# Recurrent-mixing block, then top-6-of-64 mixture of experts with shared expert

A Trainium2 kernel in Tile, and a series of changes to it. Each change is traced through the code, then its result is given.

The first half normalises the tokens, forms gated complex pairs on TensorE, VectorE and ScalarE, and scans them by doubling on VectorE in `mix` tiles. Routing then ranks each token per expert with matmuls in PSUM, and 48 indirect DMAs scatter token rows into `xs_d`, 1,024 rows per expert. The expert loop runs over 32 groups of two experts in three stages, `turn`, `up` and `turn_h` with `down`. Weights rotate through `wpool` and `wpool2`, and `collect` adds results by accumulating DMA into three DRAM sums. Experts with more than 128 tokens are finished by `further` and `single`, once inside the loop and then in a dynamic loop. Tile releases, tracked accesses and explicit edges from every scatter order the work.

## The reference

~~~python
import numpy as np
import jax
import jax.numpy as jnp
def _softmax(x, axis=-1):
    return jax.nn.softmax(x, axis=axis)
def _gelu(x):
    return jax.nn.gelu(x, approximate=True)
def _silu(x):
    return jax.nn.silu(x)
def _sigmoid(x):
    return jax.nn.sigmoid(x)
def _layernorm(x, axis=-1, eps=1e-05):
    m = jnp.mean(x, axis=axis, keepdims=True)
    v = jnp.var(x, axis=axis, keepdims=True)
    return (x - m) / jnp.sqrt(v + eps)
def _scatter_add(tgt, idx, src, axis=0):
    return tgt.at[idx].add(src)
def _segment_sum(src, seg, n):
    return jax.ops.segment_sum(src, seg, n)
kernel_name = 'mk_sandwich_d1_jaxref_r8_67650f'
def setup_inputs(seed: int=0):
    np.random.seed(seed)
    _w = jnp.asarray
    def _L0_attn_setup():
        import jax, jax.numpy as jnp
        import numpy as np
        B, T, C = (4, 512, 256)
        key = jax.random.key(seed)
        k0, k1, k2, k3 = jax.random.split(key, 4)
        s = 0.02
        x = jax.random.normal(k0, (B, T, C), jnp.float32)
        W_act = jax.random.normal(k1, (C, 2 * C), jnp.float32) * s
        W_val = jax.random.normal(k2, (C, C), jnp.float32) * s
        W_rec = jax.random.normal(k3, (C, 2 * C), jnp.float32) * s
        return {'x': x, 'W_act': W_act, 'W_val': W_val, 'W_rec': W_rec}
    _L0_attn_in = _L0_attn_setup()
    def _L0_ffn_setup():
        import jax, jax.numpy as jnp
        import numpy as np
        B, S, H = (2, 64, 256)
        E, I, K = (64, 176, 6)
        NS = 2
        SH_I = I * NS
        key = jax.random.key(seed)
        ks = jax.random.split(key, 6)
        s = 0.02
        return {'hidden_states': jax.random.normal(ks[0], (B, S, H), jnp.float32), 'gate_w': jax.random.normal(ks[1], (E, H), jnp.float32) * s, 'experts_w1': jax.random.normal(ks[2], (E, I, H), jnp.float32) * s, 'experts_w2': jax.random.normal(ks[3], (E, H, I), jnp.float32) * s, 'shared_gate_up': jax.random.normal(ks[4], (2 * SH_I, H), jnp.float32) * s, 'shared_down': jax.random.normal(ks[5], (H, SH_I), jnp.float32) * s}
    _L0_ffn_in = _L0_ffn_setup()
    _d = {'L0_attn_x': _L0_attn_in['x'], 'L0_attn_W_act': _L0_attn_in['W_act'], 'L0_attn_W_val': _L0_attn_in['W_val'], 'L0_attn_W_rec': _L0_attn_in['W_rec'], 'L0_ffn_gate_w': _L0_ffn_in['gate_w'], 'L0_ffn_experts_w1': _L0_ffn_in['experts_w1'], 'L0_ffn_experts_w2': _L0_ffn_in['experts_w2'], 'L0_ffn_shared_gate_up': _L0_ffn_in['shared_gate_up'], 'L0_ffn_shared_down': _L0_ffn_in['shared_down']}
    _x0 = _d['L0_attn_x']
    _d['L0_attn_x'] = jax.random.normal(jax.random.fold_in(jax.random.key(seed), 1), (2, 512, 256), dtype=_x0.dtype)
    del _x0
    return _d
def reference(L0_attn_x, L0_attn_W_act, L0_attn_W_val, L0_attn_W_rec, L0_ffn_gate_w, L0_ffn_experts_w1, L0_ffn_experts_w2, L0_ffn_shared_gate_up, L0_ffn_shared_down):
    def _L0_attn_ref(x, W_act, W_val, W_rec):
        import jax, jax.numpy as jnp
        import numpy as np
        B, T, C = (4, 512, 256)
        Bx, Tx, Cx = x.shape
        shifted = jnp.concatenate([jnp.zeros_like(x[:, :1]), x[:, :-1]], axis=1)
        ct = jnp.concatenate([shifted, x], axis=-1)
        xv = jax.nn.sigmoid(jax.nn.relu(jnp.einsum('btk,ck->btc', ct, W_act)))
        z = xv.reshape(Bx, Tx, Cx // 2, 2)
        re, im = (z[..., 0], z[..., 1])
        mag = jnp.sqrt(re * re + im * im)
        m = jax.lax.cummax(mag, axis=1)
        re, im = (re / m, im / m)
        def cmul(a, b):
            ar, ai = a
            br, bi = b
            return (ar * br - ai * bi, ar * bi + ai * br)
        re_p, im_p = jax.lax.associative_scan(cmul, (re, im), axis=1)
        kv = jnp.stack([re_p, im_p], axis=-1).reshape(Bx, Tx, Cx)
        r = jax.nn.sigmoid(jax.nn.relu(jnp.einsum('btk,ck->btc', ct, W_rec)))
        return jnp.einsum('btk,ck->btc', kv, W_val) * r ** 4
    def _L0_ffn_ref(hidden_states, gate_w, experts_w1, experts_w2, shared_gate_up, shared_down):
        import jax, jax.numpy as jnp
        import numpy as np
        B, S, H = (2, 64, 256)
        E, I, K = (64, 176, 6)
        NS = 2
        SH_I = I * NS
        orig_shape = hidden_states.shape
        x = hidden_states.reshape(-1, orig_shape[-1])
        router_logits = x @ gate_w.T
        probs = jax.nn.softmax(router_logits, axis=-1)
        topk_w, topk_idx = jax.lax.top_k(probs, K)
        topk_w = topk_w / jnp.sum(topk_w, axis=-1, keepdims=True)
        combine = jnp.sum(jax.nn.one_hot(topk_idx, E, dtype=x.dtype) * topk_w[..., None], axis=1)
        h = jax.nn.silu(jnp.einsum('th,eih->tei', x, experts_w1))
        y = jnp.einsum('tei,ehi->teh', h, experts_w2)
        routed_out = jnp.einsum('teh,te->th', y, combine)
        gu = x @ shared_gate_up.T
        g, u = jnp.split(gu, 2, axis=-1)
        shared_out = jax.nn.silu(g) * u @ shared_down.T
        return (routed_out + shared_out).reshape(orig_shape)
    x = L0_attn_x
    x = x + _layernorm(_L0_attn_ref(_layernorm(x, axis=-1), L0_attn_W_act, L0_attn_W_val, L0_attn_W_rec), axis=-1)
    x = x + _layernorm(_L0_ffn_ref(_layernorm(x, axis=-1), L0_ffn_gate_w, L0_ffn_experts_w1, L0_ffn_experts_w2, L0_ffn_shared_gate_up, L0_ffn_shared_down), axis=-1)
    return x
_drawn_inputs = setup_inputs
def setup_inputs(seed=0):
    import zlib
    import numpy as np
    out = dict(_drawn_inputs(seed))
    spreads = {}
    factors = {}
    for name, (base, spread) in spreads.items():
        noise = np.random.default_rng([zlib.crc32(name.encode()), seed]).standard_normal(out[name].shape)
        drawn = base * np.exp(spread * noise) if base else spread * noise
        out[name] = jnp.asarray(drawn.astype(out[name].dtype))
    for name, factor in factors.items():
        out[name] = (out[name] * factor).astype(out[name].dtype)
    return out
~~~

## The kernel

This version passes the check below.

~~~python
from contextlib import ExitStack
import concourse.bass as bass
import concourse.tile as tile
from concourse import mybir
from concourse.bass import ts
from concourse.masks import make_identity
from concourse._compat import with_exitstack
F32 = mybir.dt.float32
BF16 = mybir.dt.bfloat16
I32 = mybir.dt.int32
U32 = mybir.dt.uint32
AF = mybir.ActivationFunctionType
ALU = mybir.AluOpType
AX = mybir.AxisListType
P = 128
B, T, C = 2, 512, 256
NT = B * T
NTT = NT // P
TPB = T // P
KC = C // P
E, I, TOPK = 64, 176, 6
IB = I - P
SH = 352
EPS = 1e-5
SH_CHUNKS = [(0, 128), (128, 128), (256, 96)]
CAP = NT
NOV = NT * TOPK // P
FLOAT = 1
G = 2
NG = E // G
ID = C + E
ROW = ID + 1
WROW = 2 * I + C
NACC = 3
SEL = 131072.0
MAGIC = 12582912.0
NEG = -3.0e38
GONE = -3.3e38
FAR = 1048576.0
SYNC = mybir.DependencyInfo(mybir.DependencyClass.Sync, mybir.DependencyReason.DATA)
@with_exitstack
def block_kernel(ctx: ExitStack, tc, x, w_act, w_rec, w_val, gate, wa, wb, wb_one, sh_gu, sh_dn, out):
    nc = tc.nc
    const = ctx.enter_context(tc.tile_pool(name="const", bufs=1))
    data = ctx.enter_context(tc.tile_pool(name="data", bufs=1))
    stat = ctx.enter_context(tc.tile_pool(name="stat", bufs=4))
    work = ctx.enter_context(tc.tile_pool(name="work", bufs=2))
    FIRST, SECOND = 9, 2
    wpool = ctx.enter_context(tc.tile_pool(name="wpool", bufs=FIRST))
    dram = ctx.enter_context(tc.tile_pool(name="dram", bufs=1, space=bass.MemoryType.DRAM))
    ps = ctx.enter_context(tc.tile_pool(name="ps", bufs=7, space=bass.MemoryType.PSUM))
    mix_stack = ExitStack()
    mix = mix_stack.enter_context(tc.tile_pool(name="mix", bufs=1))
    x_sb = data.tile([P, NTT, C], F32, name="x_sb")
    for b in range(B):
        nc.sync.dma_start(x_sb[:, ts(b, TPB), :], x[b].rearrange("(i p) c -> p i c", p=P))
    w_act_sb = mix.tile([P, 4, C], F32, name="w_act_sb")
    nc.sync.dma_start(w_act_sb, w_act.rearrange("(k p) c -> p k c", p=P))
    w_rec_sb = mix.tile([P, 4, C], F32, name="w_rec_sb")
    nc.sync.dma_start(w_rec_sb, w_rec.rearrange("(k p) c -> p k c", p=P))
    w_val_sb = mix.tile([P, 2, C], F32, name="w_val_sb")
    nc.sync.dma_start(w_val_sb, w_val.rearrange("r p c -> p r c"))
    gate_sb = const.tile([P, KC, E], F32, name="gate_sb")
    nc.sync.dma_start(gate_sb, gate.rearrange("(k p) e -> p k e", p=P))
    sh_gu_sb = const.tile([P, KC, 2 * SH], F32, name="sh_gu_sb")
    nc.sync.dma_start(sh_gu_sb, sh_gu.rearrange("(k p) j -> p k j", p=P))
    sh_dn_sb = const.tile([P, len(SH_CHUNKS), C], F32, name="sh_dn_sb")
    for j, (o, n) in enumerate(SH_CHUNKS):
        nc.sync.dma_start(sh_dn_sb[:n, j, :], sh_dn[o : o + n, :])
    weights = {}
    def load_weights(g, pool):
        wa_sb = pool.tile([P, G, WROW], F32, tag="wa", name="wa_sb")
        nc.sync.dma_start(wa_sb, wa[g * G : (g + 1) * G].rearrange("g p r -> p g r"))
        wb_sb = pool.tile([G * IB, G, C], F32, tag="wb", name="wb_sb")
        nc.sync.dma_start(wb_sb, wb[g])
        weights[g] = (wa_sb, wb_sb)
    ident = const.tile([P, P], F32, name="ident")
    make_identity(nc, ident)
    eps_sb = const.tile([P, 1], F32, name="eps_sb")
    nc.gpsimd.memset(eps_sb, EPS)
    upper = const.tile([P, P], BF16, name="upper")
    nc.gpsimd.memset(upper, 1.0)
    nc.gpsimd.affine_select(
        out=upper, in_=upper, compare_op=ALU.is_ge, fill=0.0, base=0, pattern=[[1, P]],
        channel_multiplier=-1,
    )
    ones = const.tile([P, P], BF16, name="ones")
    nc.gpsimd.memset(ones, 1.0)
    big = const.tile([P, P], BF16, name="big")
    nc.gpsimd.memset(big, 0.0)
    nc.gpsimd.affine_select(
        out=big, in_=big, compare_op=ALU.not_equal, fill=SEL, base=0, pattern=[[-1, P]],
        channel_multiplier=1,
    )
    iota_i = const.tile([P, P], I32, name="iota_i")
    nc.gpsimd.iota(iota_i, pattern=[[1, P]], base=0, channel_multiplier=0)
    iota_f = const.tile([P, P], F32, name="iota_f")
    nc.gpsimd.tensor_copy(iota_f, iota_i)
    part_i = const.tile([P, 1], I32, name="part_i")
    nc.gpsimd.iota(part_i, pattern=[[0, 1]], base=0, channel_multiplier=1)
    part_f = const.tile([P, 1], F32, name="part_f")
    nc.gpsimd.tensor_copy(part_f, part_i)
    where = const.tile([P, NTT, 2], BF16, name="where")
    nc.gpsimd.tensor_scalar(where[:, :, 0], iota_f[:, :NTT], 1.0, None, ALU.add)
    nc.gpsimd.tensor_copy(where[:, :, 1], part_f.to_broadcast([P, NTT]))
    ecap = const.tile([P, TPB, E], BF16, name="ecap")
    nc.gpsimd.memset(ecap, 0.0)
    for i in range(TPB):
        nc.gpsimd.tensor_scalar(ecap[0:1, i, :], iota_f[0:1, :E], float(CAP), None, ALU.mult)
    blank = const.tile([P, ROW], F32, name="blank")
    nc.gpsimd.memset(blank[:, :ID], 0.0)
    nc.gpsimd.iota(blank[:, ID:].bitcast(I32), pattern=[[0, 1]], base=NT, channel_multiplier=1)
    xs_d = dram.tile([E * CAP, ROW], F32, name="xs_d")
    xs_v = xs_d.rearrange("(e r) c -> r e c", e=E)
    for e in range(0, E, 16):
        nc.sync.dma_start(xs_v[:P, e : e + 16, :], blank.unsqueeze(1).to_broadcast([P, 16, ROW]))
    tok_d = dram.tile([NT, ROW], F32, name="tok_d")
    tok_v = tok_d.rearrange("(i p) c -> p i c", p=P)
    sums = []
    for a in range(NACC):
        s_d = dram.tile([NT + P, C], F32, name=f"sum{a}")
        nc.sync.dma_start(
            s_d.rearrange("(i p) c -> p i c", p=P), blank[:, :C].unsqueeze(1).to_broadcast([P, NTT + 1, C])
        )
        sums.append(s_d)
    for g in range(FIRST):
        load_weights(g, wpool)
    tok = data.tile([P, NTT, ROW], F32, name="tok")
    for i in range(NTT):
        nc.gpsimd.iota(tok[:, i, ID:].bitcast(I32), pattern=[[0, 1]], base=i * P, channel_multiplier=1)
    def layernorm(dst, src, n):
        mv = stat.tile([P, TPB, 2], F32, tag="mv", name="mv")
        for i in range(n):
            st = stat.tile([P, 6], F32, tag="st", name="st")
            nc.vector.bn_stats(st, src[:, i, :])
            nc.vector.bn_aggr(mv[:, i, :], st)
        sd = stat.tile([P, TPB], F32, tag="sd", name="sd")
        nc.scalar.activation(sd[:, :n], mv[:, :n, 1], AF.Sqrt, bias=eps_sb)
        rstd = stat.tile([P, TPB], F32, tag="rstd", name="rstd")
        nc.vector.reciprocal(rstd[:, :n], sd[:, :n])
        for i in range(n):
            nc.vector.tensor_scalar(
                dst[:, i, :], src[:, i, :], mv[:, i, 0:1], rstd[:, i : i + 1], ALU.subtract, ALU.mult
            )
    def to_channel_major(dst_of, src):
        for k in range(KC):
            pt = ps.tile([P, T], F32, tag="ps", name="pt")
            for i in range(TPB):
                nc.tensor.transpose(pt[:, ts(i, P)], src[:, i, ts(k, P)], ident)
            nc.vector.tensor_copy(dst_of(k), pt)
    xnT = mix.tile([P, KC, B, T + 1], F32, name="xnT")
    nc.gpsimd.memset(xnT[:, :, :, 0:1], 0.0)
    for b in range(B):
        xn = work.tile([P, TPB, C], F32, tag="tok", name="xn", bufs=2)
        layernorm(xn, x_sb[:, ts(b, TPB), :], TPB)
        to_channel_major(lambda k: xnT[:, k, b, 1 : T + 1], xn)
    z = mix.tile([P, 2, B, T], F32, name="z")
    for b in range(B):
        for ri in range(2):
            pz = ps.tile([P, T], F32, tag="ps", name="pz")
            for kk in range(4):
                o = kk // KC
                nc.tensor.matmul(
                    pz,
                    w_act_sb[:, kk, ts(ri, P)],
                    xnT[:, kk % KC, b, o : o + T],
                    start=(kk == 0),
                    stop=(kk == 3),
                )
            nc.vector.tensor_scalar_max(z[:, ri, b, :], pz, 0.0)
        nc.scalar.activation(z[:, :, b, :], z[:, :, b, :], AF.Sigmoid)
    r4 = mix.tile([P, NTT, C], F32, name="r4")
    for i in range(0, NTT, 2):
        pr = ps.tile([P, 2, C], F32, tag="ps", name="pr")
        for j in range(2):
            b, t0 = (i + j) // TPB, ((i + j) % TPB) * P
            for kk in range(4):
                o = t0 + kk // KC
                nc.tensor.matmul(
                    pr[:, j, :],
                    xnT[:, kk % KC, b, o : o + P],
                    w_rec_sb[:, kk, :],
                    start=(kk == 0),
                    stop=(kk == 3),
                )
        rr = r4[:, i : i + 2, :]
        nc.vector.tensor_scalar_max(rr, pr, 0.0)
        nc.scalar.activation(rr, rr, AF.Sigmoid)
        nc.scalar.activation(rr, rr, AF.Square)
        nc.scalar.activation(rr, rr, AF.Square)
    t1 = mix.tile([P, NT], F32, name="t1")
    mm = mix.tile([P, NT], F32, name="mm")
    cm = mix.tile([P, NT], F32, name="cm")
    rm = mix.tile([P, NT], F32, name="rm")
    zf = z.rearrange("p r b t -> p r (b t)")
    for b in range(B):
        s = ts(b, T)
        nc.vector.tensor_mul(mm[:, s], zf[:, 0, s], zf[:, 0, s])
        nc.gpsimd.tensor_mul(t1[:, s], zf[:, 1, s], zf[:, 1, s])
        nc.vector.tensor_add(mm[:, s], mm[:, s], t1[:, s])
        nc.vector.tensor_tensor_scan(cm[:, s], mm[:, s], mm[:, s], 0.0, ALU.max, ALU.max)
        nc.scalar.activation(mm[:, s], cm[:, s], AF.Sqrt)
        nc.vector.reciprocal(rm[:, s], mm[:, s])
        nc.vector.tensor_mul(mm[:, s], rm[:, s], rm[:, s])
        nc.vector.tensor_mul(mm[:, s], mm[:, s], cm[:, s])
        nc.vector.tensor_scalar(mm[:, s], mm[:, s], -0.5, 1.5, ALU.mult, ALU.add)
        nc.vector.tensor_mul(rm[:, s], rm[:, s], mm[:, s])
        for ri in range(2):
            nc.vector.tensor_mul(zf[:, ri, s], zf[:, ri, s], rm[:, s])
    for d in range(T.bit_length() - 1):
        h = 1 << d
        n = NT // (2 * h)
        zb = zf.rearrange("p r (n w h) -> p r n w h", w=2, h=h)
        up = zb[:, :, :, 1, :]
        m1 = mix.tile([P, 2, n, h], F32, tag="m1", name="m1", bufs=2)
        m2 = mix.tile([P, 2, n, h], F32, tag="m2", name="m2", bufs=2)
        for ri, m in ((0, m1), (1, m2)):
            last = zb[:, ri, :, 0, h - 1 : h]
            for rj in range(2):
                nc.vector.tensor_mul(m[:, rj], up[:, rj], last.to_broadcast([P, n, h]))
        nc.vector.tensor_sub(up[:, 0], m1[:, 0], m2[:, 1])
        nc.vector.tensor_add(up[:, 1], m1[:, 1], m2[:, 0])
    x1 = data.tile([P, NTT, C], F32, name="x1")
    x2T = data.tile([P, KC, NT], F32, name="x2T")
    hsh = data.tile([P, len(SH_CHUNKS), NT], F32, name="hsh")
    sel = data.tile([P, NTT, E], BF16, name="sel")
    lg = data.tile([P, NTT, E + 10], F32, name="lg")
    nc.gpsimd.memset(lg[:, :, E : E + 2], NEG)
    rank = data.tile([P, NTT, E], F32, name="rank")
    slot_i = data.tile([P, NTT, TOPK], I32, name="slot_i")
    cnt = ps.tile([P, E], F32, tag="cnt", name="cnt", bufs=1)
    ysh_v = sums[0].rearrange("(i p) c -> p i c", p=P)
    scatters = []
    def shared_up(j, b):
        o, n = SH_CHUNKS[j]
        pg = ps.tile([P, T], F32, tag="ps", name="pg")
        pu = ps.tile([P, T], F32, tag="ps", name="pu")
        for pp, off in ((pg, o), (pu, SH + o)):
            for k in range(KC):
                nc.tensor.matmul(
                    pp[:n, :],
                    sh_gu_sb[:, k, off : off + n],
                    x2T[:, k, ts(b, T)],
                    start=(k == 0),
                    stop=(k == KC - 1),
                )
        hT = hsh[:, j, ts(b, T)]
        nc.scalar.activation(hT[:n, :], pg[:n, :], AF.Silu)
        nc.vector.tensor_mul(hT[:n, :], hT[:n, :], pu[:n, :])
    def shared_down(b):
        ysh = work.tile([P, TPB, C], F32, tag="tok", name="ysh", bufs=2)
        for i in range(0, TPB, 2):
            psh = ps.tile([P, 2, C], F32, tag="ps", name="psh")
            for u in range(2):
                for j, (o, n) in enumerate(SH_CHUNKS):
                    nc.tensor.matmul(
                        psh[:, u, :],
                        hsh[:n, j, ts(b * TPB + i + u, P)],
                        sh_dn_sb[:n, j, :],
                        start=(j == 0),
                        stop=(j == len(SH_CHUNKS) - 1),
                    )
            nc.scalar.copy(ysh[:, i : i + 2, :], psh)
        nc.sync.dma_start(ysh_v[:, ts(b, TPB), :], ysh)
    for b in range(B):
        bt = ts(b, TPB)
        y = work.tile([P, TPB, C], F32, tag="tok", name="y", bufs=2)
        for i in range(0, TPB, 2):
            pv = ps.tile([P, 2, C], F32, tag="ps", name="pv")
            for j in range(2):
                for ri in range(2):
                    nc.tensor.matmul(
                        pv[:, j, :],
                        z[:, ri, b, ts(i + j, P)],
                        w_val_sb[:, ri, :],
                        start=(ri == 0),
                        stop=(ri == 1),
                    )
            nc.vector.tensor_mul(y[:, i : i + 2, :], pv, r4[:, b * TPB + i : b * TPB + i + 2, :])
        x1b = x1[:, bt, :]
        layernorm(y, y, TPB)
        nc.vector.tensor_add(x1b, x_sb[:, bt, :], y)
        x2 = tok[:, bt, :C]
        layernorm(x2, x1b, TPB)
        to_channel_major(lambda k: x2T[:, k, ts(b, T)], x2)
        pl = ps.tile([P, TPB, E], F32, tag="ps", name="pl")
        for i in range(TPB):
            for k in range(KC):
                nc.tensor.matmul(
                    pl[:, i, :],
                    x2T[:, k, ts(b * TPB + i, P)],
                    gate_sb[:, k, :],
                    start=(k == 0),
                    stop=(k == KC - 1),
                )
        lb = lg[:, bt, :]
        nc.vector.tensor_copy(lb[:, :, :E], pl)
        for i in range(TPB):
            nc.vector.max(lb[:, i, E + 2 :], lb[:, i, :E])
        nc.vector.memset(lb[:, :, E + 8 :], NEG)
        rest = work.tile([P, TPB, E + 2], F32, tag="rest", name="rest", bufs=2)
        for i in range(TPB):
            nc.vector.match_replace(rest[:, i, :], lb[:, i, E + 2 :], lb[:, i, : E + 2], GONE)
        selb = sel[:, bt, :]
        nc.vector.tensor_scalar(selb, rest[:, :, :E], (NEG + GONE) / 2, None, ALU.is_lt)
        ex = work.tile([P, TPB, E + 8], F32, tag="ex", name="ex", bufs=2)
        nc.vector.tensor_tensor(
            ex, lb[:, :, : E + 8], lb[:, :, E + 2 : E + 3].to_broadcast([P, TPB, E + 8]), ALU.subtract
        )
        nc.scalar.activation(ex, ex, AF.Exp)
        code = ps.tile([P, TPB, E], F32, tag="ps", name="code")
        nc.tensor.matmul(code, upper, selb, start=True, stop=False)
        for j in range(b * TPB):
            nc.tensor.matmul(
                code, ones, sel[:, j : j + 1, :].to_broadcast([P, TPB, E]), start=False, stop=False
            )
        for j in range(TPB - 1):
            nc.tensor.matmul(
                code[:, j + 1 :, :],
                ones,
                sel[:, b * TPB + j : b * TPB + j + 1, :].to_broadcast([P, TPB - 1 - j, E]),
                start=False,
                stop=False,
            )
        nc.tensor.matmul(code, ones, ecap, start=False, stop=False)
        nc.tensor.matmul(code, big, selb, start=False, stop=True)
        for j in range(TPB):
            first, last = b == 0 and j == 0, b == B - 1 and j == TPB - 1
            nc.tensor.matmul(cnt, ones, sel[:, b * TPB + j, :], start=first, stop=last)
        nc.scalar.copy(rank[:, bt, :], code)
        slot = stat.tile([P, TPB, 8], F32, tag="slot", name="slot", bufs=2)
        for i in range(TPB):
            nc.vector.max(slot[:, i, :], code[:, i, :])
        nc.vector.tensor_scalar(slot_i[:, bt, :], slot[:, :, :TOPK], -(SEL + 1.0), None, ALU.add)
        tsum = stat.tile([P, TPB], F32, tag="tsum", name="tsum")
        nc.vector.tensor_reduce(tsum, ex[:, :, E + 2 :], AX.X, ALU.add)
        nc.vector.reciprocal(tsum, tsum)
        nc.vector.tensor_mul(tok[:, bt, C:ID], ex[:, :, :E], tsum.unsqueeze(2).to_broadcast([P, TPB, E]))
        nc.sync.dma_start(tok_v[:, bt, :], tok[:, bt, :])
        for i in range(b * TPB, (b + 1) * TPB):
            for k in range(TOPK):
                ins = nc.gpsimd.indirect_dma_start(
                    out=xs_d[:, :],
                    out_offset=bass.IndirectOffsetOnAxis(ap=slot_i[:, i, k : k + 1].bitcast(U32), axis=0),
                    in_=tok[:, i, :],
                    in_offset=None,
                ).ins
                tc.declare_no_dep(ins, group="scatters", reason="slots are distinct")
                tc.add_to_no_dep_group("scatters", ins)
                scatters.append(ins)
    for b in range(B):
        for j in range(len(SH_CHUNKS)):
            shared_up(j, b)
        shared_down(b)
    mix_stack.close()
    moe = ctx.enter_context(tc.tile_pool(name="moe", bufs=1))
    wpool2 = ctx.enter_context(tc.tile_pool(name="wpool2", bufs=SECOND))
    hstack = ExitStack()
    hpool = hstack.enter_context(tc.tile_pool(name="hpool", bufs=2))
    for g in range(FIRST, FIRST + SECOND):
        load_weights(g, wpool2)
    cnt_sb = moe.tile([P, E], F32, name="cnt_sb")
    nc.vector.tensor_copy(cnt_sb, cnt)
    ext = moe.tile([P, E], F32, name="ext")
    nc.vector.tensor_scalar(ext, cnt_sb, 1.0, 1.0 / P, ALU.max, ALU.mult)
    nc.vector.tensor_scalar(ext, ext, -64.5 / P, MAGIC, ALU.add, ALU.add)
    nc.vector.tensor_scalar(ext, ext, -MAGIC, None, ALU.add)
    ovi = moe.tile([P, E], F32, name="ovi")
    nc.vector.tensor_tensor_scan(ovi, ext, ext, 0.0, ALU.add, ALU.max)
    base = moe.tile([P, E], F32, name="base")
    nc.vector.tensor_sub(base, ext, ovi)
    nc.vector.tensor_scalar(base, base, float(P), float(P), ALU.mult, ALU.add)
    def further(now, f):
        eid = stat.tile([P, 1], F32, tag="eid", name="eid")
        at = stat.tile([P, E], F32, tag="at", name="at")
        nc.vector.tensor_scalar(at, now, 0.0, None, ALU.is_le, ALU.add, accum_out=eid)
        nc.vector.tensor_scalar(eid, eid, float(E - 1), None, ALU.min)
        one = hpool.tile([P, E], F32, tag="one", name="one")
        nc.vector.tensor_scalar(one, iota_f[:, :E], eid, None, ALU.is_equal)
        ia = stat.tile([P, 1], I32, tag="ia", name="ia")
        nc.vector.scalar_tensor_tensor(ia, eid, float(P), part_f, ALU.mult, ALU.add)
        ib = stat.tile([P, 1], I32, tag="ib", name="ib")
        nc.vector.scalar_tensor_tensor(ib, eid, float(IB), part_f, ALU.mult, ALU.add)
        pick = hpool.tile([P, NTT, E], F32, tag="pick", name="pick", bufs=1)
        start = stat.tile([P, 1], F32, tag="start", name="start")
        nc.vector.tensor_mul(pick[:, 0, :], f, one)
        nc.vector.tensor_reduce(start, pick[:, 0, :], AX.X, ALU.add)
        nc.vector.scalar_tensor_tensor(start, eid, float(CAP), start, ALU.mult, ALU.add)
        nc.vector.tensor_mul(pick, rank, one.unsqueeze(1).to_broadcast([P, NTT, E]))
        at_slot = stat.tile([P, NTT], F32, tag="at_slot", name="at_slot")
        nc.vector.tensor_reduce(at_slot, pick, AX.X, ALU.add)
        nc.vector.tensor_scalar(at_slot, at_slot, start, -(SEL + 1.0), ALU.subtract, ALU.add)
        tab = ps.tile([P, 2], F32, tag="ps", name="tab")
        for i in range(NTT):
            place = hpool.tile([P, P], BF16, tag="place", name="place", bufs=2)
            nc.vector.tensor_scalar(place, iota_f, at_slot[:, i : i + 1], None, ALU.is_equal)
            nc.tensor.matmul(tab, place, where[:, i, :], start=(i == 0), stop=(i == NTT - 1))
        tab_sb = stat.tile([P, 2], F32, tag="tab_sb", name="tab_sb")
        nc.vector.tensor_copy(tab_sb, tab)
        row = stat.tile([P, 1], F32, tag="row", name="row")
        nc.vector.scalar_tensor_tensor(
            row, tab_sb[:, 0:1], float(P), tab_sb[:, 1:2], ALU.mult, ALU.add
        )
        none = stat.tile([P, 1], F32, tag="none", name="none")
        nc.vector.tensor_scalar(none, row, 1.0, FAR, ALU.is_lt, ALU.mult)
        src = stat.tile([P, 1], I32, tag="src", name="src")
        nc.vector.scalar_tensor_tensor(src, row, -float(P), none, ALU.add, ALU.add)
        wa_f = hpool.tile([P, WROW], F32, tag="wa_f", name="wa_f", bufs=1)
        nc.gpsimd.indirect_dma_start(
            out=wa_f,
            out_offset=None,
            in_=wa.rearrange("e p r -> (e p) r"),
            in_offset=bass.IndirectOffsetOnAxis(ap=ia.bitcast(U32), axis=0),
        )
        wb_f = hpool.tile([IB, C], F32, tag="wb_f", name="wb_f", bufs=1)
        nc.gpsimd.indirect_dma_start(
            out=wb_f,
            out_offset=None,
            in_=wb_one.rearrange("e p r -> (e p) r"),
            in_offset=bass.IndirectOffsetOnAxis(ap=ib[:IB].bitcast(U32), axis=0),
        )
        xg = hpool.tile([P, ROW], F32, tag="xg_f", name="xg_f", bufs=1)
        nc.gpsimd.tensor_copy(xg, blank)
        nc.gpsimd.indirect_dma_start(
            out=xg,
            out_offset=None,
            in_=tok_d[:, :],
            in_offset=bass.IndirectOffsetOnAxis(ap=src.bitcast(U32), axis=0),
            bounds_check=NT - 1,
            oob_is_err=False,
        )
        nc.vector.tensor_mul(one, xg[:, C:ID], one)
        wt = stat.tile([P, 1], F32, tag="wt", name="wt")
        nc.vector.tensor_reduce(wt, one, AX.X, ALU.add)
        return xg, wt, wa_f, wb_f
    def after_scatters(ins):
        for w in scatters:
            tc.add_manual_dep(ins, w.name, SYNC, reason="reads what every scatter wrote")
    turns = [0]
    def collect(y, xg, q):
        a = turns[0] % NACC
        turns[0] += 1
        nc.gpsimd.indirect_dma_start(
            out=sums[a][:, :],
            out_offset=bass.IndirectOffsetOnAxis(ap=xg[:, q, ID:].bitcast(U32), axis=0),
            in_=y,
            in_offset=None,
            bounds_check=NT + P - 1,
            oob_is_err=True,
            compute_op=ALU.add,
        )
    def load(g):
        xg = hpool.tile([P, G, ROW], F32, tag="xg", name="xg", bufs=5)
        after_scatters(nc.sync.dma_start(xg, xs_v[:P, g * G : (g + 1) * G, :]).ins)
        return xg
    def turn(xg):
        px = ps.tile([P, G, KC, P], F32, tag="ps", name="px")
        for q in range(G):
            for k in range(KC):
                nc.tensor.transpose(px[:, q, k, :], xg[:, q, ts(k, P)], ident)
        xT = hpool.tile([P, G, KC, P], F32, tag="xT", name="xT")
        nc.vector.tensor_copy(xT, px)
        return xT
    def up(xT, w1s):
        ph = ps.tile([P, G, I], F32, tag="ps", name="ph")
        for q, w1 in enumerate(w1s):
            for k in range(KC):
                nc.tensor.matmul(
                    ph[:, q, :], xT[:, q, k, :], w1[:, ts(k, I)], start=(k == 0), stop=(k == KC - 1)
                )
        h = hpool.tile([P, G * I], F32, tag="h", name="h")
        nc.scalar.activation(h[:, : G * P].rearrange("p (q c) -> p q c", q=G), ph[:, :, :P], AF.Silu)
        nc.scalar.activation(h[:, G * P :].rearrange("p (q c) -> p q c", q=G), ph[:, :, P:], AF.Silu)
        return h
    def turn_h(h):
        pt = ps.tile([P, G + 1, P], F32, tag="ps", name="pht")
        for q in range(G):
            nc.tensor.transpose(pt[:, q, :], h[:, ts(q, P)], ident)
        nc.tensor.transpose(pt[: G * IB, G, :], h[:, G * P :], ident)
        hT = hpool.tile([P, G + 1, P], F32, tag="hT", name="hT")
        nc.vector.tensor_copy(hT[:, :G, :], pt[:, :G, :])
        nc.vector.tensor_copy(hT[: G * IB, G, :], pt[: G * IB, G, :])
        return hT
    def down(hT, w2s, xg, wts):
        py = ps.tile([P, G, C], F32, tag="ps", name="py")
        for q, (w2a, w2b) in enumerate(w2s):
            nc.tensor.matmul(py[:, q, :], hT[:, q, :], w2a, start=True, stop=False)
            nc.tensor.matmul(py[:, q, :], hT[: G * IB, G, :], w2b, start=False, stop=True)
        y = hpool.tile([P, G, C], F32, tag="y", name="y", bufs=4)
        for q in range(G):
            nc.scalar.activation(y[:, q, :], py[:, q, :], AF.Copy, scale=wts[q])
            collect(y[:, q, :], xg, q)
    def single(xg, wt, wa_f, wb_f):
        px = ps.tile([P, KC, P], F32, tag="ps", name="px")
        for k in range(KC):
            nc.tensor.transpose(px[:, k, :], xg[:, ts(k, P)], ident)
        xT = hpool.tile([P, KC, P], F32, tag="xT_f", name="xT_f", bufs=1)
        nc.vector.tensor_copy(xT, px)
        ph = ps.tile([P, I], F32, tag="ps", name="ph")
        for k in range(KC):
            nc.tensor.matmul(ph, xT[:, k, :], wa_f[:, ts(k, I)], start=(k == 0), stop=(k == KC - 1))
        h = hpool.tile([P, I], F32, tag="h_f", name="h_f", bufs=1)
        nc.scalar.activation(h, ph, AF.Silu)
        pt = ps.tile([P, 2, P], F32, tag="ps", name="pht")
        nc.tensor.transpose(pt[:, 0, :], h[:, :P], ident)
        nc.tensor.transpose(pt[:IB, 1, :], h[:, P:], ident)
        hT = hpool.tile([P, 2, P], F32, tag="hT_f", name="hT_f", bufs=1)
        nc.vector.tensor_copy(hT[:, 0, :], pt[:, 0, :])
        nc.vector.tensor_copy(hT[:IB, 1, :], pt[:IB, 1, :])
        py = ps.tile([P, C], F32, tag="ps", name="py")
        nc.tensor.matmul(py, hT[:, 0, :], wa_f[:, 2 * I :], start=True, stop=False)
        nc.tensor.matmul(py, hT[:IB, 1, :], wb_f, start=False, stop=True)
        y = hpool.tile([P, C], F32, tag="y_f", name="y_f", bufs=1)
        nc.scalar.activation(y, py, AF.Copy, scale=wt)
        collect(y, xg.unsqueeze(1), 0)
    AHEAD = 3
    xgs, xTs, hs, hTs = {}, {}, {}, {}
    for g in range(AHEAD):
        xgs[g] = load(g)
    loaded = FIRST + SECOND
    for n in range(NG + 2):
        if 0 <= n - 2 < NG:
            hTs[n - 2] = turn_h(hs.pop(n - 2))
        if n < NG:
            xTs[n] = turn(xgs[n])
        if 0 <= n - 1 < NG:
            wa_sb, wb_sb = weights[n - 1]
            hs[n - 1] = up(xTs.pop(n - 1), [wa_sb[:, q, : 2 * I] for q in range(G)])
        if 0 <= n - 2 < NG:
            m = n - 2
            wa_sb, wb_sb = weights[m]
            xg = xgs.pop(m)
            down(
                hTs.pop(m),
                [(wa_sb[:, q, 2 * I :], wb_sb[:, q, :]) for q in range(G)],
                xg,
                [xg[:, q, C + m * G + q : C + m * G + q + 1] for q in range(G)],
            )
            if loaded < NG:
                load_weights(loaded, wpool2 if FIRST <= m < FIRST + SECOND else wpool)
                loaded += 1
        if n + AHEAD < NG:
            xgs[n + AHEAD] = load(n + AHEAD)
        if n >= 4 and n - 4 < FLOAT:
            f = n - 4
            now, at = ovi, base
            if f:
                now = moe.tile([P, E], F32, tag="now", name="now")
                nc.vector.tensor_scalar(now, ovi, -float(f), None, ALU.add)
                at = moe.tile([P, E], F32, tag="off", name="off")
                nc.vector.tensor_scalar(at, base, float(f * P), None, ALU.add)
            single(*further(now, at))
    total = stat.tile([P, 1], I32, tag="total", name="total")
    nc.vector.tensor_scalar(total, ovi[:, E - 1 : E], -float(FLOAT), 0.0, ALU.add, ALU.max)
    ovr = moe.tile([P, E], F32, name="ovr")
    nc.vector.tensor_scalar(ovr, ovi, -float(FLOAT), None, ALU.add)
    off = moe.tile([P, E], F32, name="offr")
    nc.vector.tensor_scalar(off, base, float(FLOAT * P), None, ALU.add)
    left = nc.values_load(total[0:1, 0:1], min_val=0, max_val=NOV)
    with tc.For_i(0, left, 1):
        single(*further(ovr, off))
        nc.vector.tensor_scalar(ovr, ovr, -1.0, None, ALU.add)
        nc.vector.tensor_scalar(off, off, float(P), None, ALU.add)
    hstack.close()
    tpool = ctx.enter_context(tc.tile_pool(name="tpool", bufs=3))
    sums_v = [s_d.rearrange("(i p) c -> p i c", p=P) for s_d in sums]
    for i in range(NTT):
        yk = tpool.tile([P, NACC, C], F32, tag="yk", name="yk", bufs=8)
        for a in range(NACC):
            nc.sync.dma_start(yk[:, a, :], sums_v[a][:, i, :])
        o_sb = tpool.tile([P, 1, C], F32, tag="o_sb", name="o_sb", bufs=8)
        nc.vector.tensor_add(yk[:, 0, :], yk[:, 0, :], yk[:, 1, :])
        nc.vector.tensor_add(o_sb[:, 0, :], yk[:, 0, :], yk[:, 2, :])
        layernorm(o_sb, o_sb, 1)
        nc.gpsimd.tensor_add(o_sb[:, 0, :], o_sb[:, 0, :], x1[:, i, :])
        b, t0 = i // TPB, (i % TPB) * P
        nc.sync.dma_start(out[b, t0 : t0 + P, :], o_sb[:, 0, :])
def kernel(**inputs):
    import numpy as np
    import concourse.bacc as bacc
    from concourse.bass_utils import run_bass_kernel_spmd
    a = {k: np.asarray(v) for k, v in inputs.items()}
    w1 = a["L0_ffn_experts_w1"].reshape(E, I, KC, P).transpose(0, 3, 2, 1).reshape(E, P, KC * I)
    w2 = a["L0_ffn_experts_w2"].transpose(0, 2, 1)
    wb = np.zeros((NG, G, IB, G, C), np.float32)
    for q in range(G):
        wb[:, q, :, q, :] = w2[:, P:].reshape(NG, G, IB, C)[:, q]
    arrays = {
        "x": a["L0_attn_x"],
        "w_act": a["L0_attn_W_act"].reshape(P, 2, 2 * C).transpose(2, 1, 0).reshape(2 * C, C),
        "w_rec": a["L0_attn_W_rec"].T,
        "w_val": a["L0_attn_W_val"].reshape(C, P, 2).transpose(2, 1, 0),
        "gate": a["L0_ffn_gate_w"].T,
        "wa": np.concatenate([w1, w2[:, :P]], axis=2),
        "wb": wb.reshape(NG, G * IB, G, C),
        "wb_one": w2[:, P:],
        "sh_gu": a["L0_ffn_shared_gate_up"].T,
        "sh_dn": a["L0_ffn_shared_down"].T,
    }
    arrays = {f"in_{k}": np.ascontiguousarray(v) for k, v in arrays.items()}
    nc = bacc.Bacc("TRN2", target_bir_lowering=False, num_devices=1)
    args = [
        nc.dram_tensor(k, v.shape, mybir.dt.from_np(v.dtype), kind="ExternalInput").ap()
        for k, v in arrays.items()
    ]
    args.append(nc.dram_tensor("out", (B, T, C), F32, kind="ExternalOutput").ap())
    with tile.TileContext(nc) as tc:
        block_kernel(tc, *args)
    r = run_bass_kernel_spmd(nc, [arrays], core_ids=[0])
    return r.results[0]["out"]
~~~

## The check

Each version is built for the chip and then run in the instruction-level simulator with its race detector on. The run must end, and the outputs must be finite and agree with the reference within bounds. A version can fail by a data race (a PSUM bank conflict among them), a semaphore race, a deadlock, NaN or inf, wrong values, a read of memory that it has not written, or a refusal by the build. The simulator fills memory that was never written with NaN and refuses most reads of bytes that still belong to an earlier tile. Tile gives a tile its slot at its first write; tiles of one tag take their slots in the order in which the code first writes them, while other ready work may be reordered; a deadlock over slots is found when the kernel is built.

## Change 1, to the kernel above

~~~diff
--- before.py
+++ after.py
@@ -44,12 +44,12 @@
     const = ctx.enter_context(tc.tile_pool(name="const", bufs=1))
     data = ctx.enter_context(tc.tile_pool(name="data", bufs=1))
     stat = ctx.enter_context(tc.tile_pool(name="stat", bufs=4))
-    work = ctx.enter_context(tc.tile_pool(name="work", bufs=2))
-    FIRST, SECOND = 9, 2
+    FIRST, SECOND = 7, 3
     wpool = ctx.enter_context(tc.tile_pool(name="wpool", bufs=FIRST))
     dram = ctx.enter_context(tc.tile_pool(name="dram", bufs=1, space=bass.MemoryType.DRAM))
     ps = ctx.enter_context(tc.tile_pool(name="ps", bufs=7, space=bass.MemoryType.PSUM))
     mix_stack = ExitStack()
+    work = mix_stack.enter_context(tc.tile_pool(name="work", bufs=2))
     mix = mix_stack.enter_context(tc.tile_pool(name="mix", bufs=1))
     x_sb = data.tile([P, NTT, C], F32, name="x_sb")
     for b in range(B):
~~~

The change moves the `work` pool onto `mix_stack`, so it closes together with `mix`, and sets `FIRST, SECOND` to 7 and 3 in place of 9 and 2. Two things are to be checked: whether every `load_weights` into `wpool` gets a slot whose release does not depend on a load held up behind it, and whether every use of a `work` tile ends before later pools reuse its bytes.

`loaded` starts at 10, so the load traced after `down` of group m brings group 10 + m. Groups 0 to 6 fill the 7 `wpool` slots and 7 to 9 the 3 of `wpool2`. For m = 0 to 6 and 10 to 16 the load takes the `wpool` slot of group m, which `down` has just read; m = 7 to 9 use `wpool2`. At m = 17 group 27 goes to `wpool`, which holds 20 to 26, so it waits for `down` of group 20, three iterations on. That call needs weights 20 and `xg` 20, requested at n = 17, and, ahead of it in tag `ps`, `turn` of group 22 and `up` of group 21, none of which reads group 27; group 27 is first read by `up` at n = 28. Groups 28 to 31 wait in the same way on 21 to 24, and no wait closes a circle.

The `work` tiles are `xn`, `y`, `rest`, `ex` and `ysh`. The last is made in `shared_down`, whose loop stands before `mix_stack.close()`; later code takes tiles from other pools. A release depends on every accessor, the `ysh` store included, so first writes into those bytes follow it.

Verdict: it passes the check.

Result: the version passed the check.

## Change 2, to the kernel above

~~~diff
--- before.py
+++ after.py
@@ -450,7 +450,7 @@
             compute_op=ALU.add,
         )
     def load(g):
-        xg = hpool.tile([P, G, ROW], F32, tag="xg", name="xg", bufs=5)
+        xg = hpool.tile([P, G, ROW], F32, tag="xg", name="xg", bufs=6)
         after_scatters(nc.sync.dma_start(xg, xs_v[:P, g * G : (g + 1) * G, :]).ins)
         return xg
     def turn(xg):
~~~

The change raises the number of slots behind the `xg` tag in `load` from 5 to 6. Two things are to be checked: whether `hpool` with the sixth `xg` slot fits in SBUF beside `moe`, `wpool2` and the pools still open, and whether each `xg` load still follows every scatter into `xs_d` when a slot is free earlier.

One `xg` tile is `G` × `ROW` × 4 = 2,568 bytes per partition, 2,592 padded to 32. Six take 15,552, and the other `hpool` tags 29,792, which makes 45,344. Beside it stand `const`, `data`, `stat`, `work` and `wpool` with 144,384, `moe` with 1,536 and `wpool2` with 13,824. The total is 205,088. The Trainium skill's SBUF page leaves about 208 KiB, 212,992 bytes, usable per partition. `tpool` opens only after `hstack.close()`, so it does not stand beside `hpool`. The pool fits.

`load` hands its DMA to `after_scatters`, which adds one `SYNC` edge from each entry of `scatters`: 8 token tiles × 6 choices = 48. The list is complete before the first `load`, and the edges belong to the instruction, whichever slot it gets. With 6 slots the load of tile n + 3 takes the slot of tile n − 3, whose `collect` was traced one iteration earlier. A load may therefore be ready sooner as regards its slot, while all 48 edges still stand in front of it.

Verdict: it passes the check.

Result: the version passed the check.

## Change 3, to the kernel above

~~~diff
--- before.py
+++ after.py
@@ -348,7 +348,6 @@
                 tc.declare_no_dep(ins, group="scatters", reason="slots are distinct")
                 tc.add_to_no_dep_group("scatters", ins)
                 scatters.append(ins)
-    for b in range(B):
         for j in range(len(SH_CHUNKS)):
             shared_up(j, b)
         shared_down(b)
~~~

The change removes the second loop over `b`, so `shared_up` and `shared_down` for each batch run inside the main loop, right after that batch's scatters. Two things are to be checked: whether the `work` slots of tag `tok` can pass between `y` and `ysh` in the new order of first writes, and whether the sum in `cnt` survives the matmuls now issued between its two halves.

Tag `tok` in `work` has 2 slots, and its first writes now run `xn`, `xn`, `y`, `ysh`, `y`, `ysh`. The first `y` and `ysh` take the slots of the two `xn` tiles, freed by the transposes that feed `xnT`. The second `y` can take the first `y`'s slot, freed by `nc.vector.tensor_add(x1b, x_sb[:, bt, :], y)` of batch 0. It must also follow the first `ysh` write, which needs only batch 0 of `hsh`. The second `ysh` can take the slot of the first, freed by its store into `ysh_v`. Every release lies in work that needs no later tile of the tag, so the slots pass.

`cnt` has its own tag with `bufs=1`, a bank apart from the 7 of tag `ps`. Its 8 matmuls start at `b == 0 and j == 0` and stop in batch 1. The 12 matmuls of `shared_up` and 12 of `shared_down` in between write `ps` tiles. By the Trainium skill's PSUM page, a starting matmul clears written-bits only in its own output's bank. The half-finished `cnt` keeps its bits and data.

Verdict: it passes the check.

Result: the version passed the check.

## Change 4, to the kernel above

~~~diff
--- before.py
+++ after.py
@@ -513,7 +513,7 @@
         y = hpool.tile([P, C], F32, tag="y_f", name="y_f", bufs=1)
         nc.scalar.activation(y, py, AF.Copy, scale=wt)
         collect(y, xg.unsqueeze(1), 0)
-    AHEAD = 3
+    AHEAD = 4
     xgs, xTs, hs, hTs = {}, {}, {}, {}
     for g in range(AHEAD):
         xgs[g] = load(g)
~~~

The change sets `AHEAD` to 4, so each `xg` is requested one iteration earlier, while the `xg` tag keeps 5 slots. Two things are to be checked: whether `load(n + AHEAD)` can get a slot whose release does not depend on that load, and whether the weight loads and `turn` calls traced after it can proceed while it waits.

At iteration n the code requests tile n + 4. With 5 slots it needs, from n = 1 on, the slot of tile n − 1, since tiles n − 1 to n + 3 hold all five. Tile n − 1 is last read in `down`, as `scale` and as the index in `collect`, traced in iteration n + 1. That `down` needs `hT`, `h` and `xT` of group n − 1 and weights n − 1. Its `xg` was requested four iterations before its own `turn`, or in the opening loop. The requested tile n + 4 is first read by `turn` at iteration n + 4. The release comes from work that does not use it, so the slot arrives.

While the load waits, iteration n + 1 traces `turn(xgs[n + 1])`, whose tile was requested ahead of it in the same tag and holds a slot. The weight load there uses tags `wa` and `wb`, and its slot is freed by the `down` just traced, except that group 31, traced at n = 22, waits for `down` of group 22 at n = 24, whose weights and `xg` already hold slots. First-write order binds tiles of one tag, and the tiles that these two first write here are of other tags than `xg`, on other bytes, so both proceed past the waiting load, and no circle closes.

Verdict: it passes the check.

Result: the version passed the check.

## Change 5, on top of change 4

~~~diff
--- before.py
+++ after.py
@@ -45,7 +45,7 @@
     data = ctx.enter_context(tc.tile_pool(name="data", bufs=1))
     stat = ctx.enter_context(tc.tile_pool(name="stat", bufs=4))
     work = ctx.enter_context(tc.tile_pool(name="work", bufs=2))
-    FIRST, SECOND = 9, 2
+    FIRST, SECOND = 9, 1
     wpool = ctx.enter_context(tc.tile_pool(name="wpool", bufs=FIRST))
     dram = ctx.enter_context(tc.tile_pool(name="dram", bufs=1, space=bass.MemoryType.DRAM))
     ps = ctx.enter_context(tc.tile_pool(name="ps", bufs=7, space=bass.MemoryType.PSUM))
@@ -348,15 +348,13 @@
                 tc.declare_no_dep(ins, group="scatters", reason="slots are distinct")
                 tc.add_to_no_dep_group("scatters", ins)
                 scatters.append(ins)
-    for b in range(B):
         for j in range(len(SH_CHUNKS)):
             shared_up(j, b)
         shared_down(b)
     mix_stack.close()
     moe = ctx.enter_context(tc.tile_pool(name="moe", bufs=1))
     wpool2 = ctx.enter_context(tc.tile_pool(name="wpool2", bufs=SECOND))
-    hstack = ExitStack()
-    hpool = hstack.enter_context(tc.tile_pool(name="hpool", bufs=2))
+    hpool = ctx.enter_context(tc.tile_pool(name="hpool", bufs=2))
     for g in range(FIRST, FIRST + SECOND):
         load_weights(g, wpool2)
     cnt_sb = moe.tile([P, E], F32, name="cnt_sb")
@@ -450,7 +448,7 @@
             compute_op=ALU.add,
         )
     def load(g):
-        xg = hpool.tile([P, G, ROW], F32, tag="xg", name="xg", bufs=5)
+        xg = hpool.tile([P, G, ROW], F32, tag="xg", name="xg", bufs=6)
         after_scatters(nc.sync.dma_start(xg, xs_v[:P, g * G : (g + 1) * G, :]).ins)
         return xg
     def turn(xg):
@@ -561,14 +559,12 @@
         single(*further(ovr, off))
         nc.vector.tensor_scalar(ovr, ovr, -1.0, None, ALU.add)
         nc.vector.tensor_scalar(off, off, float(P), None, ALU.add)
-    hstack.close()
-    tpool = ctx.enter_context(tc.tile_pool(name="tpool", bufs=3))
     sums_v = [s_d.rearrange("(i p) c -> p i c", p=P) for s_d in sums]
     for i in range(NTT):
-        yk = tpool.tile([P, NACC, C], F32, tag="yk", name="yk", bufs=8)
+        yk = hpool.tile([P, NACC, C], F32, tag="yk", name="yk", bufs=4)
         for a in range(NACC):
             nc.sync.dma_start(yk[:, a, :], sums_v[a][:, i, :])
-        o_sb = tpool.tile([P, 1, C], F32, tag="o_sb", name="o_sb", bufs=8)
+        o_sb = hpool.tile([P, 1, C], F32, tag="o_sb", name="o_sb", bufs=3)
         nc.vector.tensor_add(yk[:, 0, :], yk[:, 0, :], yk[:, 1, :])
         nc.vector.tensor_add(o_sb[:, 0, :], yk[:, 0, :], yk[:, 2, :])
         layernorm(o_sb, o_sb, 1)
~~~

The change cuts `SECOND` to 1, moves the shared expert into the batch loop, gives `xg` 6 slots, and keeps `hpool` open to hold `yk` and `o_sb` with 4 and 3 slots. Two things are to be checked: whether `hpool` with all its tags fits in SBUF beside `moe`, `wpool2` and the outer pools, and whether each `wpool` slot is released without waiting on the load that needs it.

`const` takes 13,472 bytes per partition, `data` 52,768, `stat` 3,328, `work` 12,608 and the 9 slot pairs of `wpool` 62,208. All stay open, and `moe` adds 1,536 and `wpool2` 6,912, which makes 152,832. The Trainium skill's SBUF page leaves about 208 KiB, 212,992 bytes, so at most 60,160 remain.

In `hpool`, `xg` takes 6 × 2,592 = 15,552 after padding to 32 bytes, `y` 4 × 2,048 = 8,192, and the tags from `one` to `y_f` 21,600. Because the pool now stays open, `yk` adds 4 × 3,072 = 12,288 and `o_sb` 3 × 1,024 = 3,072. The sum is 60,704, above what remains by at least 544 bytes. All tags of this pool, placed without `offset=`, hold their slots together, so the early end of `xg` frees nothing for `yk`.

At the second place, group 10 + m follows `down` of group m; groups 29 to 31 wait for 20 to 22, whose weights already hold slots. That rotation is sound, yet `hpool` has no room and the build stops there.

Verdict: the build refuses it.

Result: the version was refused by the build.

~~~text
ValueError: Not enough space for pool "hpool" with 59.28125 kb per partition, max_allocated=0 in MemoryType.SB. There was 58.59375 kb per partition left
  Pool allocated at kernel.py:357
  line 604, in kernel: block_kernel(tc, *args)
~~~

## Change 6, on top of change 3

~~~diff
--- before.py
+++ after.py
@@ -45,7 +45,7 @@
     data = ctx.enter_context(tc.tile_pool(name="data", bufs=1))
     stat = ctx.enter_context(tc.tile_pool(name="stat", bufs=4))
     work = ctx.enter_context(tc.tile_pool(name="work", bufs=2))
-    FIRST, SECOND = 9, 2
+    FIRST, SECOND = 9, 1
     wpool = ctx.enter_context(tc.tile_pool(name="wpool", bufs=FIRST))
     dram = ctx.enter_context(tc.tile_pool(name="dram", bufs=1, space=bass.MemoryType.DRAM))
     ps = ctx.enter_context(tc.tile_pool(name="ps", bufs=7, space=bass.MemoryType.PSUM))
@@ -354,8 +354,7 @@
     mix_stack.close()
     moe = ctx.enter_context(tc.tile_pool(name="moe", bufs=1))
     wpool2 = ctx.enter_context(tc.tile_pool(name="wpool2", bufs=SECOND))
-    hstack = ExitStack()
-    hpool = hstack.enter_context(tc.tile_pool(name="hpool", bufs=2))
+    hpool = ctx.enter_context(tc.tile_pool(name="hpool", bufs=2))
     for g in range(FIRST, FIRST + SECOND):
         load_weights(g, wpool2)
     cnt_sb = moe.tile([P, E], F32, name="cnt_sb")
@@ -560,14 +559,12 @@
         single(*further(ovr, off))
         nc.vector.tensor_scalar(ovr, ovr, -1.0, None, ALU.add)
         nc.vector.tensor_scalar(off, off, float(P), None, ALU.add)
-    hstack.close()
-    tpool = ctx.enter_context(tc.tile_pool(name="tpool", bufs=3))
     sums_v = [s_d.rearrange("(i p) c -> p i c", p=P) for s_d in sums]
     for i in range(NTT):
-        yk = tpool.tile([P, NACC, C], F32, tag="yk", name="yk", bufs=8)
+        yk = hpool.tile([P, NACC, C], F32, tag="yk", name="yk", bufs=4)
         for a in range(NACC):
             nc.sync.dma_start(yk[:, a, :], sums_v[a][:, i, :])
-        o_sb = tpool.tile([P, 1, C], F32, tag="o_sb", name="o_sb", bufs=8)
+        o_sb = hpool.tile([P, 1, C], F32, tag="o_sb", name="o_sb", bufs=3)
         nc.vector.tensor_add(yk[:, 0, :], yk[:, 0, :], yk[:, 1, :])
         nc.vector.tensor_add(o_sb[:, 0, :], yk[:, 0, :], yk[:, 2, :])
         layernorm(o_sb, o_sb, 1)
~~~

The change sets `SECOND` to 1 and keeps `hpool` open to the end, with the final `yk` and `o_sb` tiles in it at 4 and 3 slots. Two things are to be checked: whether `hpool` with these two tags fits in SBUF beside `wpool2` and the outer pools, and whether `load_weights` can always get a `wpool` slot once group `FIRST + SECOND` is passed.

In `hpool`, `xg` takes 5 × 2,592 = 12,960 bytes per partition, `y` 8,192 and the tags from `one` to `y_f` 21,600. The tail adds `yk` at 4 × 3,072 = 12,288 and `o_sb` at 3 × 1,024 = 3,072, so the pool needs 58,112. Below it `const`, `data`, `stat`, `work` and `wpool` hold 144,384, `moe` 1,536 and the single slot pair of `wpool2` 6,912. Of the roughly 208 KiB that the Trainium skill's SBUF page gives as usable, about 60,160 bytes remain. The pool fits.

`loaded` starts at 10, so `down` of group m is followed by the load of group 10 + m. For m = 0 to 8 and 10 to 18 it takes the `wpool` slot of group m; m = 9 uses `wpool2`. At m = 19 group 29 finds `wpool` holding 20 to 28 and waits for `down` of group 20, one iteration on. That call reads weights loaded at m = 10, while group 29 is first read by `up` at n = 30. Groups 30 and 31 wait on 21 and 22, so each slot comes free.

Verdict: it passes the check.

Result: the version passed the check.

## Change 7, on top of change 6

~~~diff
--- before.py
+++ after.py
@@ -348,6 +348,7 @@
                 tc.declare_no_dep(ins, group="scatters", reason="slots are distinct")
                 tc.add_to_no_dep_group("scatters", ins)
                 scatters.append(ins)
+    for b in range(B):
         for j in range(len(SH_CHUNKS)):
             shared_up(j, b)
         shared_down(b)
@@ -448,7 +449,7 @@
             compute_op=ALU.add,
         )
     def load(g):
-        xg = hpool.tile([P, G, ROW], F32, tag="xg", name="xg", bufs=5)
+        xg = hpool.tile([P, G, ROW], F32, tag="xg", name="xg", bufs=6)
         after_scatters(nc.sync.dma_start(xg, xs_v[:P, g * G : (g + 1) * G, :]).ins)
         return xg
     def turn(xg):
~~~

The change moves the `shared_up` and `shared_down` calls back into their own loop over `b` and raises the `xg` tag from 5 slots to 6. Two things are to be checked: whether each `ysh` store into `sums[0]` lands before any `collect` adds there, and whether `hpool`, which also holds `yk` and `o_sb`, fits in SBUF with the sixth slot.

Each `shared_down` stores one `ysh` into `ysh_v[:, ts(b, TPB), :]`, 512 rows of `sums[0]`. Both calls stand before `mix_stack.close()`, and the first `collect` is traced at n = 2 of the expert loop. Both touch the same DRAM tile, so the accumulating DMA is given a wait on the store's completion, which the Trainium skill's DMA page names as the ordering between two DMAs. The stores land first.

For the second place, the pools open under `hpool` are `const`, `data`, `stat`, `work` and `wpool` with 144,384 bytes per partition, `moe` with 1,536 and `wpool2` with 6,912. Of about 208 KiB usable by the SBUF page, at most 60,160 bytes remain.

In `hpool` six `xg` slots of 2,592 take 15,552, `y` 8,192, `yk` 4 × 3,072 = 12,288, `o_sb` 3 × 1,024 = 3,072, and the tags from `one` to `y_f` 21,600. The sum is 60,704. The sixth slot carries the pool past the space by at least 544 bytes, and the build cannot place `hpool`.

Verdict: the build refuses it.

Result: the version was refused by the build.

~~~text
ValueError: Not enough space for pool "hpool" with 59.28125 kb per partition, max_allocated=0 in MemoryType.SB. There was 58.59375 kb per partition left
  Pool allocated at kernel.py:358
  line 605, in kernel: block_kernel(tc, *args)
~~~
